# A change to a kernel

A Trainium2 kernel in raw Bass. Each change is traced through the code before it is run; then its result is given, and at the end why.

## The inputs

The reference program's inputs, by name, type and shape:

~~~text
x: float32 [3125, 128]
src: int32 [100000]
dst: int32 [100000]
edge_type_4: int32 [100000]
edge_weight: float32 [100000]
L0_gnn_W1w: float32 [128, 128]
L0_gnn_W1b: float32 [128]
L0_gnn_U1w: float32 [128, 128]
L0_gnn_U1b: float32 [128]
L0_gnn_W2w: float32 [128, 128]
L0_gnn_W2b: float32 [128]
L0_gnn_U2w: float32 [128, 128]
L0_gnn_U2b: float32 [128]
L0_gnn_W3w: float32 [128, 128]
L0_gnn_W3b: float32 [128]
L0_gnn_U3w: float32 [128, 128]
L0_gnn_U3b: float32 [128]
L0_gnn_bn_g: float32 [128]
L0_gnn_bn_b: float32 [128]
L0_gnn_m_w0: float32 [128, 128]
L0_gnn_m_b0: float32 [128]
L0_gnn_m_bng: float32 [128]
L0_gnn_m_bnb: float32 [128]
L0_gnn_m_w1: float32 [128, 128]
L0_gnn_m_b1: float32 [128]
L1_gnn_W: float32 [4, 128, 128]
L1_gnn_attn_src: float32 [4, 4, 32]
L1_gnn_attn_dst: float32 [4, 4, 32]
L1_gnn_bias: float32 [128]
L1_gnn_ln_gamma: float32 [128]
L1_gnn_ln_beta: float32 [128]
L2_gnn_q_w: float32 [128, 128]
L2_gnn_q_b: float32 [128]
L2_gnn_k_w: float32 [128, 128]
L2_gnn_v_w: float32 [128, 128]
L2_gnn_out_w: float32 [128, 128]
L2_gnn_out_b: float32 [128]
L2_gnn_g1: float32 [128]
L2_gnn_b1: float32 [128]
L2_gnn_lin1_w: float32 [512, 128]
L2_gnn_lin1_b: float32 [512]
L2_gnn_lin2_w: float32 [128, 512]
L2_gnn_lin2_b: float32 [128]
L2_gnn_g2: float32 [128]
L2_gnn_b2: float32 [128]
L3_gnn_Wm: float32 [257, 128]
L3_gnn_bm: float32 [128]
L3_gnn_W1: float32 [256, 128]
L3_gnn_b1: float32 [128]
L3_gnn_W2: float32 [128, 128]
L3_gnn_b2: float32 [128]
~~~

## The kernel

This version passes the check below. Parts that the changes do not touch are left out, as marked.

~~~python
from contextlib import ExitStack, contextmanager
import concourse.bass as bass
from concourse import mybir
F32 = mybir.dt.float32
F16 = mybir.dt.float16
BF16 = mybir.dt.bfloat16
I32 = mybir.dt.int32
ALU = mybir.AluOpType
ACT = mybir.ActivationFunctionType
AX = mybir.AxisListType
P = 128
N, D, E = 3125, 128, 100000
NB = -(-N // P)
NP = NB * P
TAIL = N - (NB - 1) * P
HALF = 14
BODY = 2 * HALF
TURNS = 28
T = BODY * TURNS
EP = P * T
# ... lines 21 to 27 left out
SIZES = [3, 2, 3, 2]
PER_HALF = len(SIZES)
GROUPS = 2 * PER_HALF
# ... lines 31 to 36 left out
HALF_N = N // 2
# ... lines 38 to 71 left out
def spread(ap, axis, shape):
    return ap.unsqueeze(axis).broadcast_to(shape)
def hold(eng, sem, value):
    eng.wait_ge(sem, value)
    eng.nop(nofuse=True)
# ... lines 77 to 79 left out
    def sem(name):
        sems.append(nc.alloc_semaphore(f"{of}_{name}"))
        return sems[-1]
# ... lines 83 to 85 left out
def lanes(rows):
    return rows[0:EP, :].rearrange("(p t) f -> p t f", p=P)
def allocate(nc, ctx):
    m = Memory()
    def sb(name, shape, dt=F32):
        return ctx.enter_context(nc.sbuf_tensor(name, shape, dt))
    def dram(name, shape, dt=F32):
        return nc.dram_tensor(name, shape, dt, kind="Internal").ap()
# ... lines 94 to 102 left out
    m.whole_neg = sb("whole_neg", [P, P])
    m.start = sb("start", [P, NB], I32)
    m.end = sb("end", [P, NB], I32)
    m.has = sb("has", [P, NB])
    m.xN = sb("xN", [P, NB, D])
# ... lines 108 to 115 stand in the diff
    m.cols = sb("cols", [P, len(COLUMNS)])
    m.lin1_b = sb("lin1_b", [P, FF])
    m.rows = sb("rows", [P, len(ROWS), D])
    m.w_rel = sb("w_rel", [P, REL, D])
    m.w3 = sb("w3", [P, 5, D])
    m.edge_w = sb("edge_w", [P, D])
    m.lane_end = sb("lane_end", [P, R1])
    m.order_w = sb("order_w", [P, 1])
    m.order_top = sb("order_top", [P, 1])
    m.arena = sb("arena", [P, ARENA])
# ... lines 126 to 131 stand in the diff
    m.rows1 = dram("rows1", [EP + 1 + P, R1])
    m.rows2 = dram("rows2", [EP + 1 + P, R2])
    m.rows3 = dram("rows3", [EP + 1 + P, D])
    m.table1 = dram("table1", [NP * REL, HS])
    m.dst1 = dram("dst1", [NP, RH])
# ... lines 137 to 158 left out
def setup_phase(nc, m, I):
    with phase(nc, "setup_phase") as sem:
        A = Arena(m)
        dst = A(T, dt=I32)
# ... lines 163 to 185 stand in the diff
        w_nat = A(SLOTS, P)
        srcf = A(T)
        src_c = A(T)
        centre = A(1)
        turned_src = A(T // SRCB, P, dt=F16)
        order_i = A(2, dt=I32)
        ids = A(N)
        fixed = sem("fixed_parts_set")
        const = sem("constants_made")
        l_dst, l_edge, l_x, l_prev = sem("dst_loaded"), sem("edges_loaded"), sem("x_loaded"), sem("prev_loaded")
# ... lines 196 to 205 stand in the diff
        l_src, srcf_made = sem("src_loaded"), sem("src_as_float")
        src_done, src_kept, src_stored = sem("src_turned"), sem("src_kept"), sem("src_stored")
# ... lines 208 to 214 stand in the diff
            eng.dma_start(tile[127:128, 0:LAST], I[name][127 * T:E].rearrange("(p t) -> p t", p=1)).then_inc(s, 16)
        with nc.Block() as block:
            @block.gpsimd
# ... lines 218 to 233 stand in the diff
                         allow_small_or_imprecise_dtypes=True).then_inc(const, 1)
                eng.iota(spare_row, [[1, 1]], base=EP + 1, channel_multiplier=1,
                         allow_small_or_imprecise_dtypes=True).then_inc(const, 1)
# ... lines 237 to 249 stand in the diff
                eng.wait_ge(zeroed, 16 * ZEROS)
# ... lines 251 to 257 stand in the diff
            def _(eng):
                eng.wait_ge(fixed, 6)
# ... lines 260 to 269 stand in the diff
                for rows, width in ((m.rows1, R1), (m.rows2, R2), (m.rows3, D)):
# ... lines 271 to 279 stand in the diff
            def _(eng):
                eng.wait_ge(fixed, 6)
                load_edges(eng, m.src[:, 0:T], "src", l_src)
                eng.dma_start(m.xN[:, 0:NB - 1, :], I["x"][0:(NB - 1) * P, :].rearrange("(b p) f -> p b f", p=P)).then_inc(l_x, 16)
                eng.dma_start(m.xN[0:TAIL, NB - 1, :], I["x"][(NB - 1) * P:N, :]).then_inc(l_x, 16)
# ... lines 285 to 289 left out
                eng.dma_start(w_nat[:, LIN2:SLOTS, :], I["L2_gnn_lin2_w"].rearrange("o (j i) -> o j i", i=P)).then_inc(l_w, 16)
# ... lines 291 to 297 stand in the diff
                    eng.activation(turned_src[0:SRCB, 4 * k:4 * k + n, :], ps[0:SRCB, 3 + k, 0:n * P].rearrange("p (a b) -> p a b", b=P),
# ... lines 299 to 313 left out
                eng.dma_start(m.edge_w[:, :], I["L3_gnn_Wm"][2 * D, :].partition_broadcast(P)).then_inc(l_small, 16)
# ... lines 315 to 341 stand in the diff
                for b in range(T // SRCB):
                    t = eng.transpose(ps[0:SRCB, 3 + b // 4, (b % 4) * P:(b % 4) * P + P], src_c[:, b * SRCB:(b + 1) * SRCB], m.ident[:, :])
# ... lines 344 to 351 left out
                for k, (c, w) in enumerate(CHUNKS):
                    eng.wait_ge(wt_kept, 2)
                    if k >= 2:
                        eng.wait_ge(xt_kept, k - 1)
# ... lines 356 to 361 stand in the diff
                eng.memset(m.src[:, LAST:T + AHEAD], 0).then_inc(fixed, 1)
                eng.memset(typ[96:P, LAST:T], 0).then_inc(fixed, 1)
                eng.memset(m.val[96:P, LAST:T], 0.0).then_inc(fixed, 1)
# ... lines 365 to 412 stand in the diff
                step(eng.tensor_tensor(m.keep[:, 1:T], dstf[:, 1:T], dstf[:, 0:T - 1], ALU.is_equal))
                step(eng.tensor_tensor(m.keep[:, 0:1], dstf[:, 0:1], prev_lastf, ALU.is_equal))
                step(eng.memset(m.keep[:, T:T + BODY], 0.0))
                step(eng.tensor_scalar(m.reset[:, :], m.keep[:, :], -1.0, BIG, ALU.add, ALU.mult))
                step(eng.tensor_scalar(same, dstf, dstf[:, 0:1], None, ALU.is_equal))
                step(eng.tensor_reduce(count, same, AX.X, ALU.add))
                step(eng.tensor_tensor(firstf, count, lane_base, ALU.add))
                step(eng.tensor_copy(m.first_end[:, :], firstf))
                step(eng.tensor_tensor(firstf, firstf, spare_row, ALU.subtract))
# ... lines 422 to 427 stand in the diff
                step(eng.scalar_tensor_tensor(out=m.src_rel[:, 0:T], in0=srcf, scalar=float(REL), in1=typf, op0=ALU.mult, op1=ALU.add))
                step(eng.memset(m.src_rel[:, T:T + AHEAD], 0))
                for r in range(REL):
                    step(eng.tensor_scalar(m.other_rel[:, :, r], typf, float(r), -BIG, ALU.not_equal, ALU.mult))
                eng.wait_ge(ids_made, 1)
                step(eng.tensor_copy(m.node_ids, ids))
# ... lines 434 to 446 stand in the diff
    return list(range(first, first + SIZES[g % PER_HALF]))
# ... lines 448 to 451 left out
def layer0_edges(nc, m, I):
    with phase(nc, "layer0_edges") as sem:
        A = Arena(m)
        xr = [A(HALF, D) for _ in range(2)]
# ... lines 456 to 466 left out
        keeps = A(BODY)
        order_floor = A(1)
        repeat = A(GROUP)
        zeros = A(T * 4)
        assert A.at <= ARENA - HALF_N - 1
        ps = m.psum
        sums = ps[:, 7, 0:GROUP * SLOT].rearrange("p (k c) -> p k c", c=SLOT)
        first = sem("lane_first_row")
        landed = [sem(f"x_rows_landed{h}") for h in range(2)]
        keys_in = [sem(f"keys_landed{h}") for h in range(2)]
        carried = sem("x_carried")
        staged = sem("marks_staged")
        vals_staged = sem("weights_staged")
        weighed = sem("x_weighed")
        high_made, rest_made = sem("high_parts"), sem("rests")
        mid_made, low_made = sem("middle_parts"), sem("low_parts")
        eq_made = sem("eq_made")
        hot_made, hot_by_scalar = sem("one_hots_made"), sem("one_hots_by_scalar")
# ... lines 485 to 487 left out
# ... lines 488 to 494 stand in the diff
        def rows_free(i, g):
            return i * POOLED + pooled(g) + len(grouped(g)) + TABS
        with nc.Block() as block:
            @block.sync
            def _(eng):
                def load(h, t):
# ... lines 501 to 520 stand in the diff
                eng.wait_ge(cleared, 1)
                for k in range(RH // 4):
                    eng.dma_start(m.seg_dst[0:EP, :].rearrange("(p t) f -> p (t f)", p=P)[:, k * T * 4:(k + 1) * T * 4],
                                  zeros[:, 0:T * 4]).then_inc(dst_cleared, 16)
                eng.wait_ge(dst_cleared, 16 * (RH // 4))
            @block.gpsimd
            def _(eng):
                eng.indirect_dma_start(out=xr[1][:, HALF - 1, :], out_offset=None, in_=I["x"],
                                       in_offset=bass.IndirectOffsetOnAxis(ap=m.lane_first[:, 0:1], axis=0)).then_inc(first, 16)
# ... lines 530 to 536 stand in the diff
                        for k in range(len(grouped(g))):
                            s = pooled(g) + k
                            j = s % TABS
                            eng.wait_ge(added[j], 16 * (i * (POOLED // TABS) + s // TABS) + 16)
# ... lines 541 to 546 stand in the diff
            def _(eng):
                eng.memset(zeros, 0.0).then_inc(cleared, 1)
                eng.tensor_scalar(order_floor, m.order_w[:, 0:1], 2.5, None, ALU.mult).then_inc(order_set, 1)
                for b in range(DEEP):
                    eng.tensor_copy(xv[b][:, :, D:D + 1], spread(m.order_w[:, 0:1], 1, [P, GROUP, 1])).then_inc(order_set, 1)
                eng.wait_ge(order_set, 1 + DEEP)
                eng.engine_nop().then_inc(passed, POOLED)
                eng.engine_nop().then_inc(carried, 1)
                eng.engine_nop().then_inc(ranked, 1)
                eng.engine_nop().then_inc(eq_made, 1)
                eng.engine_nop().then_inc(hot_made, 1)
                eng.wait_ge(first, 16)
                def name_rows(i, v):
# ... lines 560 to 562 left out
                    eng.wait_ge(kept, i * GROUPS + v + 2)
                    eng.wait_ge(ranked, at + 1)
                    eng.scalar_tensor_tensor(out=repeat[:, 0:k], in0=rows[v][:, 0:k, D], scalar=order_floor, in1=of[:, TO_SPARE, cols],
                                             op0=ALU.is_gt, op1=ALU.mult).then_inc(ranked, 1)
# ... lines 567 to 569 left out
                def rest(i, q):
                    eng.wait_ge(high_made, i * PAIRS + q + 1)
                    x = xp[q % PAIRS]
                    eng.tensor_tensor(x, x, high[q % PAIRS], ALU.subtract).then_inc(rest_made, 1)
                def lowest(i, q):
                    eng.wait_ge(mid_made, i * PAIRS + q + 1)
                    eng.tensor_tensor(low[q % PAIRS], xp[q % PAIRS], mid[q % PAIRS], ALU.subtract).then_inc(low_made, 1)
                def one_hot(i, n):
# ... lines 578 to 581 left out
                    eng.tensor_scalar(hot[n % HOTS], m.node_ids, of[:, CENTRED, s:s + 1], None, ALU.is_equal).then_inc(hot_made, 1)
                def group(i, g, started):
                    h = g // PER_HALF
                    if g % PER_HALF == 0:
                        eng.wait_ge(landed[h], 16 * i + 16)
# ... lines 587 to 594 stand in the diff
                    eng.tensor_tensor(eq[g % DEEP][:, 0:k, :], keys[h][:, at % HALF:at % HALF + k, :],
                                      spread(marks[:, CENTRED, at:at + k], 2, [P, k, P]), ALU.is_equal).then_inc(eq_made, 1)
# ... lines 597 to 606 left out
                def turn(i, started):
                    eng.wait_ge(carried, i * BODY + 1)
                    if started:
                        hold(eng, ranked, (i * GROUPS - NAME_LAG) * 2 + 1)
                        hold(eng, hot_made, i * len(BY_VECTOR) - HOT_LAG + 1)
                        hold(eng, hot_by_scalar, i * len(BY_SCALAR))
                        eng.tensor_copy(old_marks, marks).then_inc(staged, 1)
                    else:
                        eng.engine_nop().then_inc(staged, 1)
                    eng.wait_ge(staged, 5 * i + 1)
                    eng.tensor_copy(keeps, m.keep[:, bass.ds(i * BODY, BODY)]).then_inc(staged, 1)
                    eng.tensor_copy(marks[:, SRC, :], m.src[:, bass.ds(i * BODY, BODY)]).then_inc(staged, 1)
                    eng.wait_ge(staged, 5 * i + 3)
                    eng.tensor_scalar(marks[:, TO_SPARE, :], marks[:, SRC, :], -1.0, m.spare[:, 0:1], ALU.mult, ALU.add).then_inc(staged, 1)
                    eng.tensor_scalar(marks[:, CENTRED, :], marks[:, SRC, :], float(-HALF_N), None, ALU.add).then_inc(staged, 1)
                    eng.wait_ge(staged, 5 * i + 5)
                    for g in range(GROUPS):
                        group(i, g, started)
# ... lines 625 to 627 left out
                last = TURNS - 1
# ... lines 629 to 635 left out
            def _(eng):
                eng.wait_ge(cleared, 1)
                for c, (_, w) in enumerate(CHUNKS):
                    eng.matmul(ps[:, c, 0:w], zeros[:, 0:P], zeros[:, 0:w], start=True, stop=False, skip_group_check=True)
                eng.nop().then_inc(summed, DEEP)
                eng.nop().then_inc(put, PLACED)
                eng.wait_ge(order_set, 1 + DEEP)
                def place(i, n):
# ... lines 644 to 646 left out
                    else:
                        eng.wait_ge(hot_made, turn_of * len(BY_VECTOR) + BY_VECTOR.index(k) + 2)
                    eng.wait_ge(low_made, i * PAIRS + n // 2 + 1)
                    for part in (high, mid, low):
                        for c, (lo, w) in enumerate(REALCH):
                            t = eng.matmul(ps[:, c, 0:w], part[n // 2 % PAIRS][:, n % 2, :], hot[n % HOTS][:, lo:lo + w], start=False, stop=False,
                                           skip_group_check=True)
                    t.then_inc(put, 1)
                def turn(i, started):
                    for g in range(GROUPS):
                        eng.wait_ge(eq_made, i * GROUPS + g + 2)
                        eng.wait_ge(weighed, i * BODY + grouped(g)[-1] + 2)
                        eng.wait_ge(kept, i * GROUPS + g + 1)
                        for k in range(len(grouped(g))):
                            t = eng.matmul(sums[:, k, 0:D + 1], eq[g % DEEP][:, k, :], xv[g % DEEP][:, k, 0:D + 1], start=True, stop=True)
                        t.then_inc(summed, 1)
                        if started or g >= PLACE_LAG:
                            place(i, g - PLACE_LAG)
# ... lines 665 to 670 left out
            def _(eng):
                eng.nop().then_inc(weighed, 1)
                eng.nop().then_inc(kept, 1)
                eng.wait_ge(order_set, 1 + DEEP)
                def keep_rows(i, v):
                    i, v = (i - 1, v + GROUPS) if v < 0 else (i, v)
                    k = len(grouped(v))
                    eng.wait_ge(summed, i * GROUPS + v + 1 + DEEP)
# ... lines 679 to 683 left out
                def one_hot(i, n):
# ... lines 685 to 689 left out
                    eng.activation(hot[n % HOTS], hot[n % HOTS], ACT.Relu, bias=m.ones[:, 0:1], scale=-1.0).then_inc(hot_by_scalar, 1)
                def turn(i, started):
                    eng.wait_ge(weighed, i * BODY + 1)
                    eng.activation(vals, m.val[:, bass.ds(i * BODY, BODY)], ACT.Copy).then_inc(vals_staged, 1)
                    eng.wait_ge(vals_staged, i + 1)
                    for g in range(GROUPS):
                        h, q = g // PER_HALF, g // 2
                        eng.wait_ge(summed, i * GROUPS + g + 1)
                        for k, s in enumerate(grouped(g)):
                            eng.wait_ge(carried, i * BODY + s + 2)
                            eng.activation(xv[g % DEEP][:, k, 0:D], xr[h][:, s % HALF, :], ACT.Copy, scale=vals[:, s:s + 1]).then_inc(weighed, 1)
# ... lines 701 to 721 left out
    def __init__(self, eng, sem, start=0):
        self.eng, self.sem, self.n = eng, sem, start
# ... lines 724 to 734 left out
    for step in range(len(CHUNKS) + len(stages) - 1):
# ... lines 736 to 738 left out
def layer0_nodes(nc, m, I):
    with phase(nc, "layer0_nodes") as sem:
        A = Arena(m)
# ... lines 742 to 758 left out
        ps = m.psum
# ... lines 760 to 791 left out
        with nc.Block() as block:
# ... lines 793 to 816 left out
            def _(eng):
                def turn_sum(k):
                    eng.wait_ge(agg_made, k + 1)
                    for n, b in enumerate(range(*blocks(k))):
                        t = eng.matmul(ps[:, k, n * P:(n + 1) * P], agg[0][:, b, :], m.ident[:, :], start=False, stop=True,
                                       skip_group_check=True)
# ... lines 823 to 859 left out
                def turn(k):
                    eng.wait_ge(x_made, k + 1)
                    if k >= 2:
                        eng.wait_ge(x_k, k - 1)
                    for n, b in enumerate(range(*blocks(k))):
                        t = eng.transpose(ps[:, k % 2, n * P:(n + 1) * P], m.xN[:, b, :], m.ident[:, :])
                    t.then_inc(x_t, 1)
# ... lines 867 to 1001 left out
        self.before = before
# ... lines 1003 to 1016 left out
    return eng.scalar_tensor_tensor(out=gap, in0=top, scalar=FLOOR, in1=e, op0=ALU.max, op1=ALU.subtract)
# ... lines 1018 to 1025 left out
def layer1_edges(nc, m, I):
    with phase(nc, "layer1_edges") as sem:
        A = Arena(m)
# ... lines 1029 to 1045 left out
        keeps = [A(HALF) for _ in range(2)]
# ... lines 1047 to 1055 left out
        scored, weighed, summed = sem("score_steps"), sem("weight_steps"), sem("sum_steps")
        exped, hot_made, masked, filled = sem("exponentials"), sem("relations_staged"), sem("features_apart"), sem("state_columns_filled")
        direct, carried = sem("last_columns_apart"), sem("running_maxima_carried")
# ... lines 1059 to 1076 left out
        with nc.Block() as block:
# ... lines 1078 to 1090 left out
            def _(eng):
                eng.indirect_dma_start(out=ed_first, out_offset=None, in_=m.dst1,
                                       in_offset=bass.IndirectOffsetOnAxis(ap=m.lane_first[:, 0:1], axis=0)).then_inc(ed_first_in, 16)
                with eng.Fori(0, LOOPS) as i:
                    for k in range(RING):
# ... lines 1096 to 1098 left out
                        for j in range(HALF):
                            eng.indirect_dma_start(out=feat[k][:, j, :], out_offset=None, in_=m.table1,
                                                   in_offset=bass.IndirectOffsetOnAxis(ap=idx[k][:, j:j + 1], axis=0)).then_inc(landed[k], 16)
# ... lines 1102 to 1135 left out
                def turn(i, last):
                    for k in range(RING):
                        eng.wait_ge(hot_made, nth(i, k) + 1)
                        eng.wait_ge(weighed, weighed_before(i, k) + 2)
                        set_apart(i, k, range(APART // 2))
                        if k + 1 < RING or not last:
                            exponentials(*half(i, k + 1))
                        set_apart(i, k, range(APART // 2, APART))
                        hold(eng, summed, sums_before(i, k))
                        stage_keeps(*half(i, k + 1))
                        eng.wait_ge(rows_free, nth(i, k) + 1)
                        fill((k - 1) % RING)
# ... lines 1148 to 1260 left out
        A = Arena(m)
# ... lines 1262 to 1266 left out
        add = [A(2, P) for _ in range(C)]
# ... lines 1268 to 1271 left out
        ps = m.psum
# ... lines 1273 to 1370 left out
        A = Arena(m)
# ... lines 1372 to 1381 left out
        ps = m.psum
# ... lines 1383 to 1436 left out
                def turn(k):
                    eng.wait_ge(x_made, k + 1)
                    eng.wait_ge(x_k, k)
                    for n, b in enumerate(range(*blocks(k))):
                        t = eng.transpose(ps[:, 0, n * P:(n + 1) * P], m.xN[:, b, :], m.ident[:, :])
                    t.then_inc(x_t, 1)
# ... lines 1443 to 1551 left out
        A = Arena(m)
# ... lines 1553 to 1564 left out
        keeps = [A(HALF) for _ in range(2)]
# ... lines 1566 to 1588 left out
                def load(i, k):
                    eng.dma_start(q[k % RING], lanes(m.seg_rows)[:, edges(i, k), :]).then_inc(q_in[k % RING], 16)
                def turn(i, last):
                    for k in range(RING):
                        hold(eng, in_psum, i * RING + k + 1)
                        if k == 0 or not last:
                            load(i, k + RING - 1)
                        hold(eng, sums_made, nth(i, k) + 2)
                        eng.dma_start(lanes(m.rows2)[:, edges(i, k), :], rows[k % 2]).then_inc(stored, 16)
                        hold(eng, stored, 16 * RING * i + 16 * k + 16)
                        eng.nop().then_inc(rows_free, 1)
# ... lines 1600 to 1633 left out
                def turn(i, last):
                    for k in range(RING):
                        h = k % 2
                        hold(eng, landed[k], 16 * HALF * (i + 1))
                        eng.activation(idx[k], m.src[:, edges(i, RING + k)], ACT.Copy).then_inc(staged[k], 1)
                        hold(eng, scores_made, nth(i, k) + 2)
                        eng.activation(ex[h], gap[h], ACT.Exp, scale=-1.0).then_inc(exped, 1)
                        stage_marks(k, edges(i, k + 2))
                        if k + 1 < RING or not last:
                            keep_query(*half(i, k + 1), by_edge[:, HALF, :])
                        hold(eng, olds_made, nth(i, k) + 1)
                        eng.activation(keeps[h], m.keep[:, edges(i, k)], ACT.Copy).then_inc(kept, 1)
                        eng.wait_ge(rows_free, i * RING + k + 1)
                        eng.activation(rows[h][:, :, SUM:MAX], gap[h][:, :, 1:COLS].rearrange("p a t -> p t a"), ACT.Exp, scale=-1.0).then_inc(filled, 1)
                        eng.activation(rows[h][:, :, MAX:R2], top[h][:, :, 1:COLS].rearrange("p a t -> p t a"), ACT.Copy).then_inc(filled, 1)
# ... lines 1649 to 1721 left out
        A = Arena(m)
# ... lines 1723 to 1739 left out
        ps = m.psum
# ... lines 1741 to 1825 left out
                def turn(k):
                    eng.wait_ge(x_made, k + 1)
                    if k >= 2:
                        eng.wait_ge(x_k, k - 1)
                    for n, b in enumerate(range(*blocks(k))):
                        t = eng.transpose(ps[:, k % 2, n * P:(n + 1) * P], m.xN[:, b, :], m.ident[:, :])
                    t.then_inc(x_t, 1)
# ... lines 1833 to 1973 left out
        A = Arena(m)
# ... lines 1975 to 1986 left out
        ps = m.psum
# ... lines 1988 to 1996 left out
        keys_in, hot_made, hot_used = sem("keys_landed"), sem("one_hots_made"), sem("one_hots_used")
# ... lines 1998 to 2000 left out
        summed, found_summed, carried, scanned = sem("messages_summed"), sem("found_messages_summed"), sem("maxima_carried"), sem("halves_scanned")
# ... lines 2002 to 2011 left out
                def load_keys(t):
                    eng.dma_start(keys, m.src_lanes[t, :].rearrange("t l -> (t l)").partition_broadcast(P)).then_inc(keys_in, 16)
# ... lines 2014 to 2179 left out
        A = Arena(m)
# ... lines 2181 to 2189 left out
        ps = m.psum
# ... lines 2191 to 2225 left out
                def turn(k):
                    eng.wait_ge(a_made, k + 1)
                    if k >= 2:
                        eng.wait_ge(a_k, k - 1)
                    for n, b in enumerate(range(*blocks(k))):
                        t = eng.transpose(ps[:, k % 2, n * P:(n + 1) * P], agg[:, b, :], m.ident[:, :])
                    t.then_inc(a_t, 1)
# ... lines 2233 to 2356 left out
~~~

## The check

Each version is built for the chip and then run in the instruction-level simulator with its race detector on. The run must end, and the outputs must be finite and agree with the reference within bounds. A version can fail by a data race, a semaphore race, a deadlock, NaN or inf, wrong values, a read of memory that it has not written, or a refusal by the build. The simulator fills memory that was never written with NaN and refuses most reads of bytes that still belong to an earlier tile. The race detector takes semaphore waits and drains, with what follows from them, as order. Queue order serves between TensorE's matmuls and transposes, except in the row-tile case below; on another engine it does not order a compute instruction's write after an earlier compute instruction's read, whatever the distance. It also counts as data races, when nothing orders them, two engines on one PSUM bank and 32-partition quadrant, reads included; two matmuls from different row tiles of one tiling mode into one bank and quadrant; and two Pool instructions in which different Q7 cores both read or both write the same 16 partitions, the cores being counted from each operand's start partition. A wait on an engine's compute instruction covers its earlier compute instructions. Most reads of SBUF or PSUM bytes last written under another tensor's name are refused, padding included.

## Change 1, to the kernel above

~~~diff
--- before.py
+++ after.py
@@ -108,8 +108,7 @@
     m.xT = sb("xT", [P, NP])
     m.ident = sb("ident", [P, P])
     m.spare = sb("spare", [P, 1])
-    m.lower = sb("lower", [P, P])
-    m.tri = sb("tri", [P, P])
+    m.late_start = sb("late_start", [P, NB], I32)
     m.ones = sb("ones", [P, P])
     m.eps = sb("eps", [P, 1])
     m.wt = sb("wt", [P, SLOTS, P])
@@ -126,6 +125,7 @@
     m.psum = ctx.enter_context(nc.psum_tensor("psum", [P, 8, 512], F32))
     m.node_ids = m.arena[:, ARENA - HALF_N - 1:ARENA].bitcast(F16)[:, 0:N]
     m.src_lanes = dram("src_lanes", [T, P], F16)
+    m.dst_rows = dram("dst_rows", [P, T], F16)
     m.seg_rows = dram("seg_rows", [EP + NP, D])
     m.seg_dst = dram("seg_dst", [EP + NP, RH])
     m.tabs = [dram(f"tab{j}", [NP + P, D]) for j in range(TABS)]
@@ -163,23 +163,23 @@
         typ = A(T, dt=I32)
         dstf = A(T)
         typf = A(T)
-        lo_i = A(T, dt=I32)
-        hi_i = A(T, dt=I32)
-        lo = A(T, dt=BF16)
-        hi = A(T, dt=BF16)
         same = A(T)
         prev_last = A(1, dt=I32)
         prev_lastf = A(1)
-        iota = A(P, dt=BF16)
-        iota_i = A(P, dt=I32)
-        nul = A(P, dt=BF16)
+        dst_c = A(T, dt=F16)
+        node_f, node_c = A(NB), A(NB)
+        lane_rows = A(NB, T, dt=F16)
+        under = A(NB, P)
+        lane_n, lane_f, within = A(NB), A(NB), A(NB)
+        lane_i = A(NB, dt=I32)
+        start_f = A(NB + 1)
+        over, early = A(NB), A(NB)
+        next_lane, corner = A(P), A(P)
+        early_start = A(NB, dt=I32)
         spare_start = A(NB)
         spare_row = A(1)
         lane_base = A(1)
-        hot_lo = [A(HALF, LOW, dt=BF16) for _ in range(2)]
-        hot_hi = [A(HALF, HIGH, dt=BF16) for _ in range(2)]
-        deg_half = A(HIGH)
-        deg, tot, incl, end1, tmp, ones_nb = (A(NB) for _ in range(6))
+        deg, end1, tmp = (A(NB) for _ in range(3))
         count, firstf, whole = A(1), A(1), A(1)
         zeros = A(BODY * D)
         neutral = A(R1 + D)
@@ -196,10 +196,9 @@
         l_w, l_small = sem("weights_loaded"), sem("small_loaded")
         zeroed, tabs_zeroed = sem("scratch_zeroed"), sem("tables_zeroed")
         prep = sem("edge_parts")
-        hot_free = [sem(f"hot_free{h}") for h in range(2)]
-        hot_made = [sem(f"hot_made{h}") for h in range(2)]
-        halves_done = sem("degrees_by_half")
-        deg_done, cum_done, whole_done = sem("degrees_counted"), sem("degrees_summed"), sem("whole_spread")
+        dst_stored, firsts_done = sem("dst_rows_stored"), sem("lane_firsts_spread")
+        rows_in = [sem(f"lane_rows_landed{g}") for g in range(NB // BY)]
+        ends_done, whole_done = sem("ends_turned"), sem("whole_spread")
         wt_done, wt_kept = sem("weights_turned"), sem("weights_kept")
         xt_done, xt_kept = sem("x_turned"), sem("x_kept")
         scattered = sem("x_scattered")
@@ -208,7 +207,6 @@
         ids_made = sem("node_ids_made")
         ps = m.psum
         WGROUPS = SLOTS // 4
-        (S_DSTF, S_LOI, S_HII, S_LO, S_HI, S_PREV) = range(1, 7)
         def load_edges(eng, tile, name, s):
             eng.dma_start(tile[0:112, :], I[name][0:112 * T].rearrange("(p t) -> p t", t=T)).then_inc(s, 16)
             eng.dma_start(tile[112:127, :], I[name][112 * T:127 * T].rearrange("(p t) -> p t", t=T)).then_inc(s, 16)
@@ -218,16 +216,16 @@
             def _(eng):
                 eng.memset(zeros, 0.0).then_inc(const, 1)
                 eng.wait_ge(const, 1)
-                eng.iota(iota_i, [[1, P]], base=0, channel_multiplier=0).then_inc(const, 1)
-                eng.memset(nul, 0.0).then_inc(const, 1)
+                eng.iota(node_f, [[P, NB]], base=0, channel_multiplier=1, allow_small_or_imprecise_dtypes=True).then_inc(const, 1)
+                eng.iota(node_c, [[P, NB]], base=-HALF_N, channel_multiplier=1, allow_small_or_imprecise_dtypes=True).then_inc(const, 1)
                 eng.memset(m.ones[:, :], 1.0).then_inc(const, 1)
                 eng.wait_ge(const, 4)
                 eng.affine_select(out=m.ident[:, :], in_=m.ones[:, :], compare_op=ALU.is_equal, fill=0.0, base=0,
                                   pattern=[[-1, P]], channel_multiplier=1).then_inc(const, 1)
-                eng.affine_select(out=m.lower[:, :], in_=m.ones[:, :], compare_op=ALU.is_gt, fill=0.0, base=0,
+                eng.affine_select(out=next_lane, in_=m.ones[:, :], compare_op=ALU.is_equal, fill=0.0, base=-1,
                                   pattern=[[-1, P]], channel_multiplier=1).then_inc(const, 1)
-                eng.affine_select(out=m.tri[:, :], in_=m.ones[:, :], compare_op=ALU.is_ge, fill=0.0, base=0,
-                                  pattern=[[1, P]], channel_multiplier=-1).then_inc(const, 1)
+                eng.affine_select(out=corner, in_=m.ones[:, :], compare_op=ALU.is_equal, fill=0.0, base=P - 1,
+                                  pattern=[[-1, P]], channel_multiplier=P).then_inc(const, 1)
                 eng.iota(spare_start, [[P, NB]], base=EP, channel_multiplier=1,
                          allow_small_or_imprecise_dtypes=True).then_inc(const, 1)
                 eng.iota(m.spare[:, :], [[1, 1]], base=NP, channel_multiplier=1,
@@ -237,13 +235,17 @@
                 eng.iota(lane_base, [[1, 1]], base=-1, channel_multiplier=T,
                          allow_small_or_imprecise_dtypes=True).then_inc(const, 1)
                 eng.memset(m.eps[:, :], EPS).then_inc(const, 1)
-                eng.memset(ones_nb, 1.0).then_inc(const, 1)
                 eng.memset(neutral[:, 0:R1], 0.0).then_inc(const, 1)
                 eng.memset(centre, float(-HALF_N)).then_inc(const, 1)
                 eng.iota(order_i[:, 0:1], [[1, 1]], base=127 + 63, channel_multiplier=-1).then_inc(const, 1)
                 eng.iota(order_i[:, 1:2], [[1, 1]], base=127 - 63, channel_multiplier=1).then_inc(const, 1)
-                eng.wait_ge(const, 17)
+                eng.wait_ge(const, 16)
                 eng.memset(neutral[:, R1 - RH:R1 + D], -BIG).then_inc(const, 1)
+                eng.wait_ge(dst_stored, 16)
+                eng.wait_ge(prep, S_LANE)
+                for b in range(NB):
+                    eng.indirect_dma_start(out=lane_rows[:, b, :], out_offset=None, in_=m.dst_rows[:, :],
+                                           in_offset=bass.IndirectOffsetOnAxis(ap=lane_i[:, b:b + 1], axis=0)).then_inc(rows_in[b // BY], 16)
                 eng.iota(ids, [[1, N]], base=-HALF_N, channel_multiplier=0,
                          allow_small_or_imprecise_dtypes=True).then_inc(ids_made, 1)
                 eng.wait_ge(l_x, 32)
@@ -251,7 +253,7 @@
                 eng.wait_ge(prep, S_START)
                 for b in range(NB):
                     eng.indirect_dma_start(out=m.seg_rows[:, :],
-                                           out_offset=bass.IndirectOffsetOnAxis(ap=m.start[:, b:b + 1], axis=0),
+                                           out_offset=bass.IndirectOffsetOnAxis(ap=early_start[:, b:b + 1], axis=0),
                                            in_=m.xN[:, b, :], in_offset=None).then_inc(scattered, 16)
                 eng.wait_ge(scattered, 16 * NB)
             @block.sync
@@ -260,10 +262,11 @@
                 load_edges(eng, dst, "dst", l_dst)
                 eng.dma_start(prev_last[1:P, :], I["dst"][0:(P - 1) * T].rearrange("(p t) -> p t", t=T)[:, T - 1:T],
                               allow_slow_non_contiguous=True).then_inc(l_prev, 16)
-                eng.wait_ge(const, 1)
-                with eng.Fori(0, TURNS) as i:
+                eng.wait_ge(prep, S_DSTC)
+                eng.dma_start(m.dst_rows[:, :], dst_c).then_inc(dst_stored, 16)
+                eng.wait_ge(const, 17)
+                with eng.Fori(0, ZEROED) as i:
                     eng.dma_start(lanes(m.seg_rows)[:, bass.ds(i * BODY, BODY), :].rearrange("p t f -> p (t f)"), zeros).then_inc(zeroed, 16)
-                eng.wait_ge(const, 18)
                 eng.dma_start(m.rows1[EP:EP + 1, :], neutral[0:1, 0:R1]).then_inc(zeroed, 16)
                 eng.dma_start(m.rows2[EP:EP + 1, :], neutral[0:1, R1 - RH - D - H2:R1 - RH + H2]).then_inc(zeroed, 16)
                 eng.dma_start(m.rows3[EP:EP + 1, :], neutral[0:1, R1:R1 + D]).then_inc(zeroed, 16)
@@ -271,9 +274,10 @@
                     eng.dma_start(rows[EP + 1:EP + 1 + P, :], zeros[:, 0:width]).then_inc(zeroed, 16)
                 eng.wait_ge(src_kept, 2)
                 eng.dma_start(m.src_lanes[0:T, :].rearrange("(b p) l -> p b l", p=SRCB), turned_src[0:SRCB]).then_inc(src_stored, 16)
-                eng.wait_ge(zeroed, 16 * ZEROS)
+                eng.wait_ge(prep, S_COUNTED)
                 for j in range(TABS):
                     eng.dma_start(m.tabs[j][0:NP, :].rearrange("(p r) f -> p (r f)", p=P), zeros[:, 0:NB * D]).then_inc(tabs_zeroed, 16)
+                eng.wait_ge(zeroed, 16 * ZEROS)
                 eng.wait_ge(src_stored, 16)
                 eng.wait_ge(tabs_zeroed, 16 * TABS)
             @block.scalar
@@ -291,7 +295,7 @@
                 eng.wait_ge(l_src, 48)
                 eng.wait_ge(fixed, 6)
                 eng.activation(srcf, m.src[:, 0:T], ACT.Copy).then_inc(srcf_made, 1)
-                eng.wait_ge(const, 18)
+                eng.wait_ge(const, 17)
                 eng.activation(src_c, m.src[:, 0:T], ACT.Identity, bias=centre).then_inc(srcf_made, 1)
                 eng.wait_ge(src_done, 1)
                 for k, n in enumerate((4, T // SRCB - 4)):
@@ -315,27 +319,9 @@
                 eng.wait_ge(l_small, 16 * SMALL)
             @block.tensor
             def _(eng):
-                eng.wait_ge(const, 18)
-                degrees = ps[0:LOW, 7, 0:HIGH]
-                eng.matmul(degrees, nul[:, 0:LOW], nul[:, 0:HIGH], start=True, stop=False)
-                for h in range(2):
-                    eng.nop().then_inc(hot_free[h], 1)
-                with eng.Fori(0, TURNS) as i:
-                    for h in range(2):
-                        eng.wait_ge(hot_made[h], 2 * i + 2)
-                        for j in range(HALF):
-                            t = eng.matmul(degrees, hot_lo[h][:, j, :], hot_hi[h][:, j, :], start=False, stop=False,
-                                           skip_group_check=True)
-                        t.then_inc(hot_free[h], 1)
-                eng.matmul(degrees, nul[:, 0:LOW], nul[:, 0:HIGH], start=False, stop=True).then_inc(halves_done, 1)
-                eng.wait_ge(prep, S_HALVES)
-                by_two = deg_half[0:LOW, :].rearrange("p (b k) -> p k b", k=2)
-                for k in range(2):
-                    t = eng.matmul(ps[k * LOW:(k + 1) * LOW, 5, 0:NB], m.ident[0:LOW, 0:LOW], by_two[:, k, :], start=True, stop=True)
-                t.then_inc(deg_done, 1)
-                eng.wait_ge(prep, S_DEG)
-                eng.matmul(ps[:, 6, 0:NB], m.tri[:, :], deg, start=True, stop=True)
-                eng.matmul(ps[:, 6, 64:64 + NB], m.ones[:, :], deg, start=True, stop=True).then_inc(cum_done, 1)
+                eng.wait_ge(const, 17)
+                eng.wait_ge(prep, S_DSTF)
+                eng.matmul(ps[:, 7, 0:P], dstf[:, 0:1].broadcast_to([P, P]), m.ident[:, :], start=True, stop=True).then_inc(firsts_done, 1)
                 eng.wait_ge(prep, S_WHOLE)
                 eng.matmul(ps[:, 5, P:2 * P], whole.broadcast_to([P, P]), m.ident[:, :], start=True, stop=True).then_inc(whole_done, 1)
                 eng.wait_ge(srcf_made, 2)
@@ -356,6 +342,9 @@
                     for b in range(w // P):
                         t = eng.transpose(ps[:, k % 2, b * P:b * P + P], m.xN[:, c // P + b, :], m.ident[:, :])
                     t.then_inc(xt_done, 1)
+                eng.wait_ge(prep, S_STARTF)
+                eng.matmul(ps[:, 6, 0:NB], next_lane, start_f[:, 0:NB], start=True, stop=False)
+                eng.matmul(ps[:, 6, 0:NB], corner, start_f[:, 1:NB + 1], start=False, stop=True).then_inc(ends_done, 1)
             @block.vector
             def _(eng):
                 eng.memset(dst[96:P, LAST:T], NP - 1).then_inc(fixed, 1)
@@ -365,48 +354,24 @@
                 eng.memset(prev_last, -1).then_inc(fixed, 1)
                 eng.memset(m.xN[:, NB - 1, :], 0.0).then_inc(fixed, 1)
                 eng.wait_ge(l_dst, 48)
-                eng.tensor_copy(dstf, dst).then_inc(prep, 1)
-                eng.tensor_scalar(lo_i, dst, LOW - 1, None, ALU.bitwise_and).then_inc(prep, 1)
-                eng.tensor_scalar(hi_i, dst, 6, None, ALU.logical_shift_right).then_inc(prep, 1)
-                eng.wait_ge(prep, S_LOI)
-                eng.tensor_copy(lo, lo_i).then_inc(prep, 1)
-                eng.wait_ge(prep, S_HII)
-                eng.tensor_copy(hi, hi_i).then_inc(prep, 1)
-                eng.wait_ge(const, 18)
-                eng.tensor_scalar(m.order_w[:, :].bitcast(I32), order_i[:, 0:1], 23, None, ALU.logical_shift_left)
-                eng.tensor_scalar(m.order_top[:, :].bitcast(I32), order_i[:, 1:2], 23, None, ALU.logical_shift_left)
-                eng.tensor_copy(iota, iota_i).then_inc(prep, 1)
-                eng.wait_ge(prep, S_PREV)
-                with eng.Fori(0, TURNS) as i:
-                    for h in range(2):
-                        eng.wait_ge(hot_free[h], i + 1)
-                        eng.tensor_tensor(hot_lo[h], spread(iota[:, 0:LOW], 1, [P, HALF, LOW]),
-                                          spread(lo[:, bass.ds(i * BODY + h * HALF, HALF)], 2, [P, HALF, LOW]), ALU.is_equal).then_inc(hot_made[h], 1)
-                        eng.tensor_tensor(hot_hi[h], spread(iota[:, 0:HIGH], 1, [P, HALF, HIGH]),
-                                          spread(hi[:, bass.ds(i * BODY + h * HALF, HALF)], 2, [P, HALF, HIGH]), ALU.is_equal).then_inc(hot_made[h], 1)
-                n = S_PREV
+                n = 0
                 def step(ins):
                     nonlocal n
                     n += 1
                     ins.then_inc(prep, 1)
                     eng.wait_ge(prep, n)
                     return n
-                eng.wait_ge(halves_done, 1)
-                assert step(eng.tensor_copy(deg_half[0:LOW, :], ps[0:LOW, 7, 0:HIGH])) == S_HALVES
-                eng.wait_ge(deg_done, 1)
-                assert step(eng.tensor_copy(deg, ps[:, 5, 0:NB])) == S_DEG
-                eng.wait_ge(cum_done, 1)
-                step(eng.tensor_copy(tot, ps[:, 6, 64:64 + NB]))
-                step(eng.tensor_tensor_scan(incl, ones_nb, tot, 0.0, ALU.mult, ALU.add))
-                step(eng.tensor_tensor(incl, incl, tot, ALU.subtract))
-                step(eng.tensor_tensor(end1, ps[:, 6, 0:NB], incl, ALU.add))
-                step(eng.tensor_scalar(m.has[:, :], deg, 1.0, None, ALU.min))
-                step(eng.tensor_tensor(tmp, end1, deg, ALU.subtract))
-                step(eng.tensor_tensor(tmp, tmp, spare_start, ALU.subtract))
-                step(eng.tensor_tensor(tmp, tmp, m.has[:, :], ALU.mult))
-                assert step(eng.tensor_tensor(m.start[:, :], tmp, spare_start, ALU.add)) == S_START
-                step(eng.scalar_tensor_tensor(out=tmp, in0=end1, scalar=float(-1 - EP), in1=m.has[:, :], op0=ALU.add, op1=ALU.mult))
-                step(eng.tensor_scalar(m.end[:, :], tmp, float(EP), None, ALU.add))
+                assert step(eng.tensor_copy(dstf, dst)) == S_DSTF
+                assert step(eng.tensor_scalar(dst_c, dstf, float(-HALF_N), None, ALU.add)) == S_DSTC
+                eng.wait_ge(const, 17)
+                eng.tensor_scalar(m.order_w[:, :].bitcast(I32), order_i[:, 0:1], 23, None, ALU.logical_shift_left)
+                eng.tensor_scalar(m.order_top[:, :].bitcast(I32), order_i[:, 1:2], 23, None, ALU.logical_shift_left)
+                eng.wait_ge(firsts_done, 1)
+                step(eng.tensor_tensor(under, spread(ps[:, 7, 0:P], 1, [P, NB, P]), spread(node_f, 2, [P, NB, P]), ALU.is_lt))
+                step(eng.tensor_reduce(lane_n, under, AX.X, ALU.add))
+                assert step(eng.tensor_scalar(lane_i, lane_n, -1.0, 0.0, ALU.add, ALU.max)) == S_LANE
+                step(eng.tensor_scalar(lane_f, lane_n, -1.0, 0.0, ALU.add, ALU.max))
+                step(eng.memset(start_f[:, NB:NB + 1], float(EP)))
                 eng.wait_ge(l_prev, 16)
                 step(eng.tensor_copy(prev_lastf, prev_last))
                 assert step(eng.tensor_tensor(whole, dstf[:, T - 1:T], prev_lastf, ALU.is_equal)) == S_WHOLE
@@ -422,6 +387,29 @@
                 step(eng.tensor_tensor(firstf, firstf, m.keep[:, 0:1], ALU.mult))
                 step(eng.tensor_tensor(m.first_fix[:, :], firstf, spare_row, ALU.add))
                 step(eng.tensor_copy(m.lane_first[:, :], dst[:, 0:1]))
+                for b in range(NB):
+                    if b % BY == 0:
+                        eng.wait_ge(rows_in[b // BY], 16 * BY)
+                    step(eng.tensor_scalar(lane_rows[:, b, :], lane_rows[:, b, :], node_c[:, b:b + 1], None, ALU.is_lt))
+                    last = step(eng.tensor_reduce(within[:, b:b + 1], lane_rows[:, b, :], AX.X, ALU.add))
+                assert last == S_COUNTED
+                assert step(eng.scalar_tensor_tensor(out=start_f[:, 0:NB], in0=lane_f, scalar=float(T), in1=within, op0=ALU.mult, op1=ALU.add)) == S_STARTF
+                eng.wait_ge(ends_done, 1)
+                step(eng.tensor_copy(end1, ps[:, 6, 0:NB]))
+                step(eng.tensor_tensor(deg, end1, start_f[:, 0:NB], ALU.subtract))
+                step(eng.tensor_scalar(m.has[:, :], deg, 1.0, None, ALU.min))
+                step(eng.tensor_tensor(tmp, start_f[:, 0:NB], spare_start, ALU.subtract))
+                step(eng.tensor_tensor(tmp, tmp, m.has[:, :], ALU.mult))
+                step(eng.tensor_tensor(m.start[:, :], tmp, spare_start, ALU.add))
+                step(eng.tensor_scalar(early, within, float(EARLY * BODY), None, ALU.is_lt))
+                step(eng.tensor_scalar(over, within, float(T), None, ALU.is_equal))
+                step(eng.tensor_tensor(early, early, over, ALU.add))
+                step(eng.tensor_tensor(over, tmp, early, ALU.mult))
+                assert step(eng.tensor_tensor(early_start, over, spare_start, ALU.add)) == S_START
+                step(eng.tensor_tensor(tmp, tmp, over, ALU.subtract))
+                step(eng.tensor_tensor(m.late_start[:, :], tmp, spare_start, ALU.add))
+                step(eng.scalar_tensor_tensor(out=tmp, in0=end1, scalar=float(-1 - EP), in1=m.has[:, :], op0=ALU.add, op1=ALU.mult))
+                step(eng.tensor_scalar(m.end[:, :], tmp, float(EP), None, ALU.add))
                 eng.wait_ge(l_edge, 16 * 6)
                 eng.wait_ge(srcf_made, 1)
                 step(eng.tensor_copy(typf, typ))
@@ -434,13 +422,15 @@
                 eng.wait_ge(whole_done, 1)
                 step(eng.tensor_scalar(m.whole_neg[:, :], ps[:, 5, P:2 * P], -1.0, BIG, ALU.add, ALU.mult))
 SRCB = 112
-LOW, HIGH = 64, 2 * NB
-S_HALVES = 7
-S_DEG = 8
-S_START = 17
-S_WHOLE = 21
-assert 2 * LOW == P and HIGH <= P
-ZEROS = TURNS + 6
+BY = 5
+S_DSTF, S_DSTC, S_LANE, S_WHOLE = 1, 2, 5, 9
+S_COUNTED = 21 + 2 * NB
+S_STARTF = S_COUNTED + 1
+S_START = S_STARTF + 11
+assert NB % BY == 0
+ZEROED, CLEARING, EARLY = 10, 4, 6
+ZEROS = ZEROED + 6
+assert CLEARING < EARLY <= ZEROED
 SMALL = len(COLUMNS) + 1 + len(ROWS) + 1 + 5 + 1
 def grouped(g):
     first = (g // PER_HALF) * HALF + sum(SIZES[:g % PER_HALF]) + g % PER_HALF
@@ -488,7 +478,7 @@
         summed = sem("rows_summed")
         kept = sem("rows_kept")
         added = [sem(f"added{j}") for j in range(TABS)]
-        cleared = sem("zeros_set")
+        cleared, rows_cleared, late_put = sem("zeros_set"), sem("edge_rows_cleared"), sem("late_rows_scattered")
         order_set = sem("order_set")
         dst_cleared = sem("dst_scores_cleared")
         passed = sem("adds_passed")
@@ -501,20 +491,41 @@
                     eng.dma_start(xr[h], lanes(m.seg_rows)[:, t, :]).then_inc(landed[h], 16)
                 def load_keys(h, t):
                     eng.dma_start(keys[h], m.src_lanes[t, :].rearrange("t l -> (t l)").partition_broadcast(P)).then_inc(keys_in[h], 16)
+                left = list(range(2 * ZEROED, 2 * TURNS))
+                def clear_some(point):
+                    for c in left[point::4 * CLEARING]:
+                        eng.dma_start(lanes(m.seg_rows)[:, c * HALF:(c + 1) * HALF, :].rearrange("p t f -> p (t f)"),
+                                      zeros[:, 0:HALF * D]).then_inc(rows_cleared, 16)
+                def turn(i, clearing=None):
+                    hold(eng, carried, i * BODY + 2)
+                    hold(eng, weighed, i * BODY + 1)
+                    load(1, bass.ds(i * BODY + HALF, HALF))
+                    if clearing is not None:
+                        clear_some(4 * clearing)
+                    hold(eng, eq_made, i * GROUPS + PER_HALF + 1)
+                    load_keys(0, bass.ds(i * BODY + BODY, HALF))
+                    if clearing is not None:
+                        clear_some(4 * clearing + 1)
+                    hold(eng, carried, i * BODY + HALF + 2)
+                    hold(eng, weighed, i * BODY + HALF + 1)
+                    load(0, bass.ds(i * BODY + BODY, HALF))
+                    if clearing is not None:
+                        clear_some(4 * clearing + 2)
+                    hold(eng, eq_made, i * GROUPS + GROUPS + 1)
+                    load_keys(1, bass.ds(i * BODY + BODY + HALF, HALF))
+                    if clearing is not None:
+                        clear_some(4 * clearing + 3)
                 load(0, bass.ds(0, HALF))
                 load_keys(0, bass.ds(0, HALF))
                 load_keys(1, bass.ds(HALF, HALF))
-                with eng.Fori(0, TURNS - 1) as i:
-                    hold(eng, carried, i * BODY + 2)
-                    hold(eng, weighed, i * BODY + 1)
-                    load(1, bass.ds(i * BODY + HALF, HALF))
-                    hold(eng, eq_made, i * GROUPS + PER_HALF + 1)
-                    load_keys(0, bass.ds(i * BODY + BODY, HALF))
-                    hold(eng, carried, i * BODY + HALF + 2)
-                    hold(eng, weighed, i * BODY + HALF + 1)
-                    load(0, bass.ds(i * BODY + BODY, HALF))
-                    hold(eng, eq_made, i * GROUPS + GROUPS + 1)
-                    load_keys(1, bass.ds(i * BODY + BODY + HALF, HALF))
+                eng.wait_ge(cleared, 1)
+                for i in range(CLEARING):
+                    turn(i, clearing=i)
+                for i in range(CLEARING, EARLY - 1):
+                    turn(i)
+                eng.wait_ge(late_put, 16 * NB)
+                with eng.Fori(EARLY - 1, TURNS - 1) as i:
+                    turn(i)
                 hold(eng, carried, (TURNS - 1) * BODY + 2)
                 hold(eng, weighed, (TURNS - 1) * BODY + 1)
                 load(1, bass.ds((TURNS - 1) * BODY + HALF, HALF))
@@ -530,7 +541,7 @@
                 eng.wait_ge(cleared, 1)
                 for j in range(TABS):
                     eng.dma_start(m.tabs[j][NP:NP + P, :], zeros[:, 0:D]).then_inc(added[j], 16)
-                with eng.Fori(0, TURNS) as i:
+                def turn(i):
                     for g in range(GROUPS):
                         eng.wait_ge(kept, i * GROUPS + g + 2)
                         eng.wait_ge(ranked, (i * GROUPS + g + 1) * 2 + 1)
@@ -541,6 +552,14 @@
                             eng.nop(nofuse=True).then_inc(passed, 1)
                             eng.indirect_dma_start(out=m.tabs[j], out_offset=bass.IndirectOffsetOnAxis(ap=idx[g][:, k:k + 1], axis=0),
                                                    in_=rows[g][:, k, 0:D], in_offset=None, compute_op=ALU.add).then_inc(added[j], 16)
+                with eng.Fori(0, CLEARING) as i:
+                    turn(i)
+                eng.wait_ge(rows_cleared, 16 * 2 * (TURNS - ZEROED))
+                for b in range(NB):
+                    eng.indirect_dma_start(out=m.seg_rows, out_offset=bass.IndirectOffsetOnAxis(ap=m.late_start[:, b:b + 1], axis=0),
+                                           in_=m.xN[:, b, :], in_offset=None).then_inc(late_put, 16)
+                with eng.Fori(CLEARING, TURNS) as i:
+                    turn(i)
                 for j in range(TABS):
                     eng.wait_ge(added[j], 16 + 16 * TURNS * (POOLED // TABS))
             @block.vector
@@ -587,8 +606,9 @@
                     for s in grouped(g) + [placed(g)]:
                         j = s % HALF
                         prev = xr[h][:, j - 1, :] if j else xr[1 - h][:, HALF - 1, :]
-                        hold(eng, carried, i * BODY + s + 1)
-                        eng.copy_predicated(xr[h][:, j, :], keeps[:, s:s + 1].bitcast(I32).broadcast_to([P, D]), prev).then_inc(carried, 1)
+                        eng.wait_ge(carried, i * BODY + s + 1)
+                        eng.scalar_tensor_tensor(out=xr[h][:, j, :], in0=prev, scalar=keeps[:, s:s + 1], in1=xr[h][:, j, :],
+                                                 op0=ALU.mult, op1=ALU.add).then_inc(carried, 1)
                     eng.wait_ge(keys_in[h], 16 * i + 16)
                     eng.wait_ge(summed, i * GROUPS + g + 1)
                     at, k = grouped(g)[0], len(grouped(g))
~~~

### Trace

1. Hunks in order.
- allocate: `lower`, `tri` go; `late_start` [P, NB] I32 and DRAM `dst_rows` [P, T] F16 come.
- setup arena: histogram tiles go; `dst_c`, `node_f`, `node_c`, `lane_rows` (25×784 F16), `under`, `start_f`, `next_lane`, `corner`, `early_start` come. Semaphores `dst_stored`, `firsts_done`, `rows_in[0..4]`, `ends_done`.
- setup gpsimd: new iotas and masks, one `const` increment fewer, 25 gathers of `dst_rows`, scatter by `early_start`.
- setup sync: stores `dst_c`, zeroes 10 turns of `seg_rows`, moves waits.
- setup scalar, tensor: `const` 17; matmuls into banks 7 and 6.
- setup vector: segment starts by search; new step constants.
- layer0 sync: clears the remaining `seg_rows` in turns 0..3, waits on `late_put`.
- layer0 gpsimd: late scatter after turn 3.
- layer0 vector: `copy_predicated` becomes multiply-add; `hold` becomes `wait_ge`.

2. `const` count: zeros 1, node_f 2, node_c 3, ones 4, ident 5, next_lane 6, corner 7, spare_start 8, spare 9, spare_row 10, lane_base 11, eps 12, neutral 13, centre 14, order_i 15 and 16, last memset 17. Waits at 4, 16, 17 match; sync's wait at 17 covers the `neutral` stores.

3. `prep` count: dstf 1, dst_c 2, under 3, lane_n 4, lane_i 5, lane_f 6, memset 7, prev_lastf 8, whole 9. Nine steps from `keep` to the subtract give 18, three more give 21. The loop adds 50: 71 = S_COUNTED. S_STARTF = 72; end1 73, deg, has, tmp, tmp, start 78, early, over, early, over 82, early_start 83 = S_START. The asserts hold.

4. Cycle in setup? dst_c (2) → sync store → `dst_stored`; dstf (1) → matmul → `firsts_done` → lane_i (5) → gathers → `rows_in[g]` at 80, five DMAs each, one semaphore per group. Tensor's last pair waits for 72 after the x transposes, which depend on `wt_kept` and `xt_kept`; their producers are left out (lines 299 to 313, 344 to 351). Printed vector code up to step 83 does not increment them. Sync waits S_COUNTED after the `src_lanes` store, and vector never waits on sync beyond `l_dst`, `l_prev`, `dst_stored`. `ids_made` is issued before gpsimd's `S_START` wait. No printed cycle.

5. PSUM banks. Bank 7: written after prep 1, read by step 3 after `firsts_done`; the `whole` matmul into bank 5 waits for prep 9, later than that read. Bank 5 is read after `whole_done`. Source transposes use banks 3 + b//4 for b < 7, so 3 and 4. Bank 6: first matmul `start=True`, second accumulates in the same group; vector reads after `ends_done`. Whether the weight transposes in the left-out lines use bank 6 or 7 cannot be seen. The x transposes wait `wt_kept` 2 before the bank-6 pair is issued, and the x transposes themselves use banks 0 and 1.

6. Values of the search. `dstf[:,0:1].broadcast_to` as lhsT against ident gives out[m, n] = first dst of lane n. `lane_n` counts lanes whose first dst is below the node; lane = max(lane_n−1, 0). With sorted dst, start = lane·784 + count of entries below the node in that lane. Centred ids run from −1562 to 3199−1562 = 1637, below 2048, so they are exact in F16. `within` is an fp32 sum of 0/1. `next_lane` is one where p − j − 1 = 0, so out[m] = start[m+1]. `corner`: 127 + 128p − j = 0 only at p = 0, j = 127, so out[127, b] = start_f[0, b+1], with column NB set to EP by step 7. Node 3199 owns the padding up to EP. Correct.

7. Early and late split. early = (within < 168) + (within == 784); exclusive. within == 784 puts the start at column 0 of the next lane, which is early. For nodes without edges tmp = 0, so both indices are the spare row EP + node, unique per partition and block. Late starts lie in columns 168..783.

8. Setup scatter against zeroing: gpsimd waits `zeroed` 16·16 (10 loop DMAs plus 6). The loop zeroes columns 0..279 under `lanes`; early targets are below 168. The dropped sync wait before the table zeroing guarded no shared bytes: both only read `zeros`. Sync still waits `zeroed` before the block closes.

9. Layer0 clears. `left` = 20..55, 36 chunks of 14 columns, 280..783; points 0..15 with stride 16 take each once. gpsimd waits 16·2·18 = 576 = 36·16, the full count. `zeros[:, 0:1792]` fits in T·4 = 3136 and is ordered by the new `cleared` wait. Loads during turns 0..3 reach column 4·28+13 = 125, disjoint from the clears.

10. Late scatter against the loads. Turn 4 on sync runs before the `late_put` wait and loads columns 126..139 and 140..153. Turn 5, after the wait at 400 = 16·25, loads 154..167 and 168..181. So every column from 168 up is read after the scatter. Does the race detector take an indirect destination as the whole tensor? Check it against loads of turns 0..4, which read `seg_rows` with nothing ordering them against the scatter: the scatter follows only `rows_cleared`, and turn 4's loads follow `carried`, `weighed`. By actual indices the rows differ (168 upward, or spare rows ≥ EP, against ≤ 153). The Trainium skill does not say how the detector resolves indirect targets; the bytes touched are disjoint.

11. Spare rows: written in setup, waited by `scattered`, rewritten after the phase change; each index once per DMA. The lane-first gather reads `I["x"]`, untouched.

12. Deadlock in layer0? gpsimd's wait for `rows_cleared` follows its turn 3, and sync's clears need `eq_made` 3·8+9 = 33, inside turn 3. Sync's `late_put` wait follows its turn 4, which needs vector through turn 4's `eq_made` 41; that needs `passed` from gpsimd's turn 4 at most, issued after the scatter, which does not depend on sync's turn 4. gpsimd's turn 3 needs `kept`, `ranked` lagging into turn 4, fed by loads from sync's turns up to 3, which come before the `late_put` wait. The lags are left out; `passed` starts one full turn ahead (POOLED), so vector's turn 4 needs only gpsimd's turn 3, interleaved as data arrives. No cycle.

13. Multiply-add carry. xr[j] = prev·keep + xr[j]. keep = 1 means a non-start position, zero from steps 8 and 9; keep = 0 means a start, where prev is finite and drops out. Lane column 0 uses the `first` gather. Results equal the predicated copy. `keeps` is fp32 (the bitcast goes), all three inputs start at partition 0. Each op waits `carried` for its predecessor, closing the same-engine read after write. For j = 0 the previous half's last column cannot be reloaded early: sync holds `carried` i·28+2 and +16. The wait is now attached without the nop; at g % 4 == 0 it stacks with `landed`, register-valued, and `keys_in`/`summed` already stack two such waits before `tensor_tensor`.

14. Space: added lane_rows 39,200 B + under 12,800 + dst_c 1,568 + masks 1,024 ≈ 55 KB; removed lo_i, hi_i 6,272, lo, hi 3,136, hot tiles 6,384 ≈ 16 KB. ARENA is left out, so the total cannot be formed. `m.node_ids` at the arena end is written from `ids`; an overlap would depend on that total. Printed code has no other use of `m.lower` or `m.tri`.

15. Weighing. Counts, indices and coverage agree; no printed line yields a certain fault. The riskiest new access is the late scatter into `seg_rows` beside the running loads, closed by `eng.wait_ge(late_put, 16 * NB)` before turn 5 and `eng.wait_ge(rows_cleared, ...)` before the scatter. Remaining risks lie in bank 7 against unseen weight transposes and in arena size. A pass is expected.

Verdict before the run: it passes the check (chance of passing: 62 in 100).

### Result

The version passed the check. It also gave the right result on a Trainium2 chip.

## Why change 1 passed

A near version produced NaN or inf:

~~~text
NonfiniteError: seg_rows has 221696 nan elements, 96.65178571428571%
~~~

From that version to this one (the hunks that bear on the fault; 8 others are left out):

~~~diff
--- before.py
+++ after.py
@@ -248,8 +250,9 @@
                          allow_small_or_imprecise_dtypes=True).then_inc(ids_made, 1)
                 eng.wait_ge(l_x, 32)
+                eng.wait_ge(zeroed, 16 * ZEROS)
                 eng.wait_ge(prep, S_START)
                 for b in range(NB):
                     eng.indirect_dma_start(out=m.seg_rows[:, :],
-                                           out_offset=bass.IndirectOffsetOnAxis(ap=m.start[:, b:b + 1], axis=0),
+                                           out_offset=bass.IndirectOffsetOnAxis(ap=early_start[:, b:b + 1], axis=0),
                                            in_=m.xN[:, b, :], in_offset=None).then_inc(scattered, 16)
                 eng.wait_ge(scattered, 16 * NB)
@@ -263,4 +266,6 @@
                 eng.dma_start(m.dst_rows[:, :], dst_c).then_inc(dst_stored, 16)
                 eng.wait_ge(const, 17)
+                with eng.Fori(0, ZEROED) as i:
+                    eng.dma_start(lanes(m.seg_rows)[:, bass.ds(i * BODY, BODY), :].rearrange("p t f -> p (t f)"), zeros).then_inc(zeroed, 16)
                 eng.dma_start(m.rows1[EP:EP + 1, :], neutral[0:1, 0:R1]).then_inc(zeroed, 16)
                 eng.dma_start(m.rows2[EP:EP + 1, :], neutral[0:1, R1 - RH - D - H2:R1 - RH + H2]).then_inc(zeroed, 16)
@@ -415,7 +427,9 @@
 S_COUNTED = 21 + 2 * NB
 S_STARTF = S_COUNTED + 1
-S_START = S_STARTF + 6
+S_START = S_STARTF + 11
 assert NB % BY == 0
-ZEROS = 6
+ZEROED, CLEARING, EARLY = 10, 4, 6
+ZEROS = ZEROED + 6
+assert CLEARING < EARLY <= ZEROED
 SMALL = len(COLUMNS) + 1 + len(ROWS) + 1 + 5 + 1
 def grouped(g):
@@ -478,36 +492,43 @@
                 def load_keys(h, t):
                     eng.dma_start(keys[h], m.src_lanes[t, :].rearrange("t l -> (t l)").partition_broadcast(P)).then_inc(keys_in[h], 16)
-                def clear_rows(t):
-                    eng.dma_start(lanes(m.seg_rows)[:, t, :].rearrange("p t f -> p (t f)"), zeros[:, 0:HALF * D]).then_inc(rows_cleared, 16)
-                def turn(i, first):
+                left = list(range(2 * ZEROED, 2 * TURNS))
+                def clear_some(point):
+                    for c in left[point::4 * CLEARING]:
+                        eng.dma_start(lanes(m.seg_rows)[:, c * HALF:(c + 1) * HALF, :].rearrange("p t f -> p (t f)"),
+                                      zeros[:, 0:HALF * D]).then_inc(rows_cleared, 16)
+                def turn(i, clearing=None):
                     hold(eng, carried, i * BODY + 2)
                     hold(eng, weighed, i * BODY + 1)
                     load(1, bass.ds(i * BODY + HALF, HALF))
-                    if not first:
-                        clear_rows(bass.ds(i * BODY - HALF, HALF))
+                    if clearing is not None:
+                        clear_some(4 * clearing)
                     hold(eng, eq_made, i * GROUPS + PER_HALF + 1)
                     load_keys(0, bass.ds(i * BODY + BODY, HALF))
+                    if clearing is not None:
+                        clear_some(4 * clearing + 1)
                     hold(eng, carried, i * BODY + HALF + 2)
                     hold(eng, weighed, i * BODY + HALF + 1)
                     load(0, bass.ds(i * BODY + BODY, HALF))
-                    clear_rows(bass.ds(i * BODY, HALF))
+                    if clearing is not None:
+                        clear_some(4 * clearing + 2)
                     hold(eng, eq_made, i * GROUPS + GROUPS + 1)
                     load_keys(1, bass.ds(i * BODY + BODY + HALF, HALF))
+                    if clearing is not None:
+                        clear_some(4 * clearing + 3)
                 load(0, bass.ds(0, HALF))
                 load_keys(0, bass.ds(0, HALF))
                 load_keys(1, bass.ds(HALF, HALF))
                 eng.wait_ge(cleared, 1)
-                turn(0, True)
-                with eng.Fori(1, TURNS - 1) as i:
-                    turn(i, False)
-                last = (TURNS - 1) * BODY
-                hold(eng, carried, last + 2)
-                hold(eng, weighed, last + 1)
-                load(1, bass.ds(last + HALF, HALF))
-                clear_rows(bass.ds(last - HALF, HALF))
-                hold(eng, carried, last + BODY + 1)
-                clear_rows(bass.ds(last, HALF))
-                clear_rows(bass.ds(last + HALF, HALF))
-                eng.wait_ge(rows_cleared, 16 * 2 * TURNS)
+                for i in range(CLEARING):
+                    turn(i, clearing=i)
+                for i in range(CLEARING, EARLY - 1):
+                    turn(i)
+                eng.wait_ge(late_put, 16 * NB)
+                with eng.Fori(EARLY - 1, TURNS - 1) as i:
+                    turn(i)
+                hold(eng, carried, (TURNS - 1) * BODY + 2)
+                hold(eng, weighed, (TURNS - 1) * BODY + 1)
+                load(1, bass.ds((TURNS - 1) * BODY + HALF, HALF))
+                eng.wait_ge(cleared, 1)
                 for k in range(RH // 4):
                     eng.dma_start(m.seg_dst[0:EP, :].rearrange("(p t) f -> p (t f)", p=P)[:, k * T * 4:(k + 1) * T * 4],
@@ -532,4 +553,12 @@
                             eng.indirect_dma_start(out=m.tabs[j], out_offset=bass.IndirectOffsetOnAxis(ap=idx[g][:, k:k + 1], axis=0),
                                                    in_=rows[g][:, k, 0:D], in_offset=None, compute_op=ALU.add).then_inc(added[j], 16)
+                with eng.Fori(0, CLEARING) as i:
+                    turn(i)
+                eng.wait_ge(rows_cleared, 16 * 2 * (TURNS - ZEROED))
+                for b in range(NB):
+                    eng.indirect_dma_start(out=m.seg_rows, out_offset=bass.IndirectOffsetOnAxis(ap=m.late_start[:, b:b + 1], axis=0),
+                                           in_=m.xN[:, b, :], in_offset=None).then_inc(late_put, 16)
+                with eng.Fori(CLEARING, TURNS) as i:
+                    turn(i)
                 for j in range(TABS):
                     eng.wait_ge(added[j], 16 + 16 * TURNS * (POOLED // TABS))
@@ -578,6 +607,7 @@
                         j = s % HALF
                         prev = xr[h][:, j - 1, :] if j else xr[1 - h][:, HALF - 1, :]
-                        hold(eng, carried, i * BODY + s + 1)
-                        eng.copy_predicated(xr[h][:, j, :], keeps[:, s:s + 1].bitcast(I32).broadcast_to([P, D]), prev).then_inc(carried, 1)
+                        eng.wait_ge(carried, i * BODY + s + 1)
+                        eng.scalar_tensor_tensor(out=xr[h][:, j, :], in0=prev, scalar=keeps[:, s:s + 1], in1=xr[h][:, j, :],
+                                                 op0=ALU.mult, op1=ALU.add).then_inc(carried, 1)
                     eng.wait_ge(keys_in[h], 16 * i + 16)
                     eng.wait_ge(summed, i * GROUPS + g + 1)
~~~

The weakest place is the content of `seg_rows` at the moment `load` reads it. The new carry `xr[j] = prev·keep + xr[j]` uses every loaded row, so each row must already hold zero or a scattered `xN` row. That rule comes from the code; the checker adds that unwritten memory is NaN.

Setup's `Fori(0, ZEROED)` zeroes columns 0..279, and `eng.wait_ge(zeroed, 16 * ZEROS)` puts the early scatter (columns below 168) after it. `clear_some` covers chunks 20..55, columns 280..783. The late scatter follows `eng.wait_ge(rows_cleared, 16 * 2 * (TURNS - ZEROED))` = 576. `eng.wait_ge(late_put, 16 * NB)` precedes turn 5, which first loads column 168.

The near version had no zeroing loop in setup, and `clear_rows` cleared a half only behind the loads. The message fits the first such load: 221696 is 96.65% of 229376 = 128·14·128, one half of `xr`. That is 1732 unwritten rows against 60 scattered ones. The message names no instruction, so `load(0, bass.ds(0, HALF))` is the likely read. That version still used `copy_predicated`, which replaces non-start rows, so harm on a chip is unclear (not run). With the multiply-add, such rows would enter the sums.

The trace in hindsight. The forecast was right. Steps 8, 9 and 13 decided it: every column is zeroed before its load, and step 10 placed column 168 after `late_put`. One clause of step 10 is false: that nothing orders the loads of turns 0..4 against the late scatter, which follows only `rows_cleared`. The scatter stands after gpsimd's turn 3, whose last `eng.wait_ge(kept, i * GROUPS + g + 2)` asks for 33; through `summed`, `weighed`, `carried` and `landed` this puts every load through column 125 before it. Turn 4's loads, of columns 126..153, are the ones the printed waits do not order against it, and for those the argument from disjoint rows is needed. Steps 4, 5, 12 and 14 rested on left-out lines (`wt_kept` and `xt_kept` producers, the banks of the weight transposes, the lags, `ARENA`). The pass settles them for the check, including the doubt in step 10 on indirect targets: no race was reported between the late scatter and the loads that may run beside it. The chip run gave the right result for these inputs.

To carry over. When zeroing of a DRAM scratch is moved, split or deferred into a pipelined loop, list for each loaded column range the clear and the scatter that precede it and the wait that orders them. This matters most where a predicated copy becomes a multiply-add that consumes every loaded row.
